# A change to a kernel

A Trainium2 kernel in raw Bass. Each change is traced through the code before it is run; then its result is given, and at the end why.

## The reference

~~~python
import numpy as np
import jax
import jax.numpy as jnp
def _softmax(x, axis=-1):
    return jax.nn.softmax(x, axis=axis)
def _gelu(x):
    return jax.nn.gelu(x, approximate=True)
def _silu(x):
    return jax.nn.silu(x)
def _sigmoid(x):
    return jax.nn.sigmoid(x)
def _layernorm(x, axis=-1, eps=1e-05):
    m = jnp.mean(x, axis=axis, keepdims=True)
    v = jnp.var(x, axis=axis, keepdims=True)
    return (x - m) / jnp.sqrt(v + eps)
def _scatter_add(tgt, idx, src, axis=0):
    return tgt.at[idx].add(src)
def _segment_sum(src, seg, n):
    return jax.ops.segment_sum(src, seg, n)
kernel_name = 'mk_seq_postln_d1_jaxref_r8_889007'
def setup_inputs(seed: int=0):
    np.random.seed(seed)
    _w = jnp.asarray
    def _L0_attn_setup():
        import jax, jax.numpy as jnp
        import numpy as np
        D_MODEL = 128
        N_HEADS = 16
        LAMBDA = 0.5
        EPS = 1e-09
        key = jax.random.key(seed)
        ks = jax.random.split(key, 5)
        B, L, D = (2, 256, D_MODEL)
        scale = 1.0 / np.sqrt(D)
        return {'x': jax.random.normal(ks[0], (B, L, D), dtype=jnp.float32), 'Wq': jax.random.normal(ks[1], (D, D), dtype=jnp.float32) * scale, 'bq': jnp.zeros((D,), dtype=jnp.float32), 'Wk': jax.random.normal(ks[2], (D, D), dtype=jnp.float32) * scale, 'bk': jnp.zeros((D,), dtype=jnp.float32), 'Wv': jax.random.normal(ks[3], (D, D), dtype=jnp.float32) * scale, 'bv': jnp.zeros((D,), dtype=jnp.float32), 'Wo': jax.random.normal(ks[4], (D, D), dtype=jnp.float32) * scale, 'bo': jnp.zeros((D,), dtype=jnp.float32)}
    _L0_attn_in = _L0_attn_setup()
    def _L0_ffn_setup():
        import jax, jax.numpy as jnp
        import numpy as np
        JITTER_EPS = 0.01
        def phi_routing(logits, jitter_eps=JITTER_EPS):
            m, sel = jax.lax.top_k(logits, 2)
            T, E = logits.shape
            m1 = m[:, :1]
            factor1 = jnp.maximum(jnp.abs(logits), m1)
            mask1 = (m1 - logits) / factor1 > 2.0 * jitter_eps
            p1 = jax.nn.softmax(jnp.where(mask1, -jnp.inf, logits), axis=-1)
            mult1 = jnp.take_along_axis(p1, sel[:, :1], axis=-1)
            m2 = m[:, 1:2]
            factor2 = jnp.maximum(jnp.abs(logits), m2)
            mask2 = (m2 - logits) / factor2 > 2.0 * jitter_eps
            drop_top1 = jnp.arange(E)[None, :] == sel[:, :1]
            p2 = jax.nn.softmax(jnp.where(mask2 | drop_top1, -jnp.inf, logits), axis=-1)
            mult2 = jnp.take_along_axis(p2, sel[:, 1:2], axis=-1)
            return (jnp.concatenate([mult1, mult2], axis=-1), sel)
        key = jax.random.key(seed)
        k = jax.random.split(key, 5)
        B, S, H, F, E = (1, 64, 128, 512, 8)
        return {'hidden_states': jax.random.normal(k[0], (B, S, H), jnp.float32), 'gate_w': jax.random.normal(k[1], (E, H), jnp.float32) * 0.02, 'w1': jax.random.normal(k[2], (E, F, H), jnp.float32) * 0.02, 'w2': jax.random.normal(k[3], (E, H, F), jnp.float32) * 0.02, 'w3': jax.random.normal(k[4], (E, F, H), jnp.float32) * 0.02}
    _L0_ffn_in = _L0_ffn_setup()
    _d = {'L0_attn_x': _L0_attn_in['x'], 'L0_attn_Wq': _L0_attn_in['Wq'], 'L0_attn_bq': _L0_attn_in['bq'], 'L0_attn_Wk': _L0_attn_in['Wk'], 'L0_attn_bk': _L0_attn_in['bk'], 'L0_attn_Wv': _L0_attn_in['Wv'], 'L0_attn_bv': _L0_attn_in['bv'], 'L0_attn_Wo': _L0_attn_in['Wo'], 'L0_attn_bo': _L0_attn_in['bo'], 'L0_ffn_gate_w': _L0_ffn_in['gate_w'], 'L0_ffn_w1': _L0_ffn_in['w1'], 'L0_ffn_w2': _L0_ffn_in['w2'], 'L0_ffn_w3': _L0_ffn_in['w3']}
    _x0 = _d['L0_attn_x']
    _d['L0_attn_x'] = jax.random.normal(jax.random.fold_in(jax.random.key(seed), 1), (16, 512, 128), dtype=_x0.dtype)
    del _x0
    return _d
def reference(L0_attn_x, L0_attn_Wq, L0_attn_bq, L0_attn_Wk, L0_attn_bk, L0_attn_Wv, L0_attn_bv, L0_attn_Wo, L0_attn_bo, L0_ffn_gate_w, L0_ffn_w1, L0_ffn_w2, L0_ffn_w3):
    def _L0_attn_ref(x, Wq, bq, Wk, bk, Wv, bv, Wo, bo):
        import jax, jax.numpy as jnp
        import numpy as np
        D_MODEL = 128
        N_HEADS = 16
        LAMBDA = 0.5
        EPS = 1e-09
        B, L, D = x.shape
        H = N_HEADS
        dk = D // H
        def heads(y):
            return y.reshape(B, L, H, dk).transpose(0, 2, 1, 3)
        Q = heads(x @ Wq.T + bq)
        K = heads(x @ Wk.T + bk)
        V = heads(x @ Wv.T + bv)
        scores = jnp.einsum('bhqd,bhkd->bhqk', Q, K) / jnp.sqrt(jnp.float32(dk))
        probs = jax.nn.softmax(scores, axis=-1)
        intervened = probs.at[:, :, :, 0].set(0.0)
        denom = jnp.clip(intervened.sum(axis=-1, keepdims=True), 1e-09, None)
        intervened = intervened / denom
        combined = probs + LAMBDA * (intervened - probs)
        attn_out = jnp.einsum('bhqk,bhkd->bhqd', combined, V)
        attn_out = attn_out.transpose(0, 2, 1, 3).reshape(B, L, D)
        return attn_out @ Wo.T + bo
    def _L0_ffn_ref(hidden_states, gate_w, w1, w2, w3):
        import jax, jax.numpy as jnp
        import numpy as np
        JITTER_EPS = 0.01
        def phi_routing(logits, jitter_eps=JITTER_EPS):
            m, sel = jax.lax.top_k(logits, 2)
            T, E = logits.shape
            m1 = m[:, :1]
            factor1 = jnp.maximum(jnp.abs(logits), m1)
            mask1 = (m1 - logits) / factor1 > 2.0 * jitter_eps
            p1 = jax.nn.softmax(jnp.where(mask1, -jnp.inf, logits), axis=-1)
            mult1 = jnp.take_along_axis(p1, sel[:, :1], axis=-1)
            m2 = m[:, 1:2]
            factor2 = jnp.maximum(jnp.abs(logits), m2)
            mask2 = (m2 - logits) / factor2 > 2.0 * jitter_eps
            drop_top1 = jnp.arange(E)[None, :] == sel[:, :1]
            p2 = jax.nn.softmax(jnp.where(mask2 | drop_top1, -jnp.inf, logits), axis=-1)
            mult2 = jnp.take_along_axis(p2, sel[:, 1:2], axis=-1)
            return (jnp.concatenate([mult1, mult2], axis=-1), sel)
        B, S, H = hidden_states.shape
        E = w1.shape[0]
        x = hidden_states.reshape(-1, H)
        logits = x @ gate_w.T
        routing_weights, selected = phi_routing(logits)
        T = x.shape[0]
        wte = jnp.zeros((T, E), x.dtype).at[jnp.arange(T)[:, None], selected].add(routing_weights)
        out = jnp.zeros_like(x)
        for e in range(E):
            h = jax.nn.silu(x @ w1[e].T) * (x @ w3[e].T)
            out = out + wte[:, e:e + 1] * (h @ w2[e].T)
        return out.reshape(B, S, H)
    x = L0_attn_x
    x = _layernorm(x + _L0_attn_ref(x, L0_attn_Wq, L0_attn_bq, L0_attn_Wk, L0_attn_bk, L0_attn_Wv, L0_attn_bv, L0_attn_Wo, L0_attn_bo), axis=-1)
    x = _layernorm(x + _L0_ffn_ref(x, L0_ffn_gate_w, L0_ffn_w1, L0_ffn_w2, L0_ffn_w3), axis=-1)
    return x
_drawn_inputs = setup_inputs
def setup_inputs(seed=0):
    import zlib
    import numpy as np
    out = dict(_drawn_inputs(seed))
    spreads = {'L0_attn_bq': (0.0, 0.756),
     'L0_attn_bk': (0.0, 0.8),
     'L0_attn_bv': (0.0, 0.1),
     'L0_attn_bo': (0.0, 0.1)}
    factors = {'L0_ffn_gate_w': 3.968, 'L0_ffn_w1': 3.481, 'L0_ffn_w2': 3.463, 'L0_ffn_w3': 3.464}
    for name, (base, spread) in spreads.items():
        noise = np.random.default_rng([zlib.crc32(name.encode()), seed]).standard_normal(out[name].shape)
        drawn = base * np.exp(spread * noise) if base else spread * noise
        out[name] = jnp.asarray(drawn.astype(out[name].dtype))
    for name, factor in factors.items():
        out[name] = (out[name] * factor).astype(out[name].dtype)
    return out
~~~

## The kernel

This version passes the check below. Parts that the changes do not touch are left out, as marked.

~~~python
from contextlib import ExitStack
import numpy as np
import concourse.bass as bass
from concourse import mybir
P = 128
NB, L, D = 16, 512, 128
NH = 16
DK = D // NH
NT = NB * L
QC = L // P
HG = 4
NG = NH // HG
# ... lines 13 to 16 left out
E, F = 8, 512
FC = F // P
HALVES = 2
TK = HALVES * P
REGION = NT + TK
TILES = 2 * NT // TK + E - 1
ROUTED = NB - 3
FIRST = 2 * ROUTED * L // TK - (E - 1)
ROW = 132
SKIP = 1 << 20
EPS = 1e-5
JITTER2 = 0.02
SCALE = float(1.0 / np.sqrt(np.float32(DK)))
BIG = 3.0e38
def layer(nc, xT, x, wqT, wkT, wvT, woT, bq, bk, bv, bo, gateT, w1T, w3T, w2T, out):
    f32, bf16, i32 = mybir.dt.float32, mybir.dt.bfloat16, mybir.dt.int32
    ALU, ACT, AXX = mybir.AluOpType, mybir.ActivationFunctionType, mybir.AxisListType.X
# ... lines 34 to 36 left out
    rows_d = nc.dram_tensor("rows_d", [E * REGION + E * TK, ROW], f32).ap()
# ... lines 38 to 42 left out
    with ctx:
        def sb(name, shape, dt=f32):
            return ctx.enter_context(nc.sbuf_tensor(name + "_sb", shape, dt))
        def sem(name):
            return ctx.enter_context(nc.semaphore(name))
# ... lines 48 to 63 left out
        full = [sb(f"full_{n}", [P, L]) for n in "qk"]
        qk_parts = [sb(f"{n}_parts", [P, PARTS, L], bf16) for n in "qk"]
# ... lines 66 to 70 left out
        TN = sb("TN", [P, NG, L // VW, VW])
        recips = sb("recips", [P, 2, NG * QC * HG])
        T1, T2 = (sb(n, [P, NG, L // VW, DK]) for n in ("T1", "T2"))
        attn = sb("attn", [P, L // VW, NG, DK])
        attnT = sb("attnT", [D, L])
        attn_out = sb("attn_out", [P, QC, D])
# ... lines 77 to 94 stand in the diff
        kept = sb("kept", [P, 2, QC, E])
        expd = sb("expd", [P, 2, QC, E])
# ... lines 97 to 104 stand in the diff
        f_meanvar = sb("final_meanvar", [P, 2, QC, 2])
        f_negmean, f_shift = sb("final_negmean", [P, 2, QC]), sb("final_shift", [P, 2, QC])
        f_vareps, f_rstd = sb("final_vareps", [P, 2, QC]), sb("final_rstd", [P, 2, QC])
        partition = sb("partition", [P, 1])
        tab = sb("tab", [1, 5, TILES])
        tabc = sb("tabc", [1, 7, E])
        tabi, end_i = sb("tabi", [1, E], i32), sb("end_i", [1, E], i32)
        row0_i = sb("row0_i", [1, TILES], i32)
        woff_i = sb("woff_i", [1, TILES], i32)
        def psum(name, banks):
            return ctx.enter_context(nc.psum_tensor(name, [P, banks, L], f32))
# ... lines 116 to 142 left out
        s_weights, s_weights_last = sem("weights"), 16 * 12
        s_const = sem("constants")
        s_ones, s_const_dve = sem("rows_of_ones"), sem("constants_dve")
        s_pool_const = sem("pool_constant")
        s_xT, s_x = [sem(f"xT_loaded{n}") for n in range(2)], sem("x_loaded")
        s_split, s_split_step = sem("qk_split"), sem("qk_split_step")
        s_parts_stored = [sem(f"{n}_parts_stored") for n in "qk"]
        s_qk_loaded, UNIT_LOADS = [sem(f"qk_loaded{n}") for n in range(2 * NG)], 16 * 2 * PARTS
        s_v_step = sem("values_without_key0")
        s_mx_ready, s_mx_done = sem("mx_ready"), sem("mx_done")
        s_m_split, s_m_split_step = sem("m_split"), sem("m_split_step")
        s_m_loaded = [sem(f"m_loaded{n}") for n in range(2)]
        s_ring_ready, s_ring_done = sem("ring_ready"), sem("ring_done")
# ... lines 156 to 164 stand in the diff
        s_w13, s_w2 = sem("expert_weights_in"), sem("expert_weights_out")
        s_xg = [sem(f"xg_loaded{n}") for n in range(RING)]
        s_xgt_ready, s_xgt = sem("xgt_ready"), sem("xgt_drained")
        s_up, s_lin, s_silu, s_h = sem("up_ready"), sem("lin_ready"), sem("silu_done"), sem("h_done")
        s_w_copied = sem("tile_weights_copied")
        s_y_ready, s_y = sem("y_ready"), sem("y_drained")
        s_y_out = [sem(f"y_scattered{n}") for n in range(YRING)]
        s_f_in = [sem(f"final_loaded{n}") for n in range(FRING)]
        s_f_step, s_f_var, s_f_rstd = sem("final_step"), sem("final_var"), sem("final_rstd")
        s_f_shift, s_f_sum, s_zeroed = sem("final_shift"), sem("final_sum"), sem("y_zeroed")
        s_f_norm_dve, s_f_norm_act = sem("final_norm_dve"), sem("final_norm_act")
        s_f_stored = [sem(f"final_stored{n}") for n in range(FRING)]
        UNITS, STEPS = NB * NG, 2 * QC
        PERIODS = range(-3 * NG, NB * NG)
        def is_unit(u):
            return 0 <= u < UNITS
        def is_seq(b):
# ... lines 182 to 188 stand in the diff
                if is_unit(p):
                    ring_at["st", p, 2 * k] = ring_count
                    ring_at["st", p, 2 * k + 1] = ring_count + 1
                    ring_count += 2
                if k == 1 and is_unit(p + 1):
                    ring_at["mT", p + 1] = ring_count
                    ring_count += 1
                if (p % NG, k) in BEHIND:
                    name, off = BEHIND[p % NG, k]
                    if is_seq(p // NG + off):
                        ring_at[name, p // NG + off] = ring_count
                        ring_count += 1
        TAIL_RING = {(1, 1): ("px", NB - 2), (3, 0): ("wo", NB - 1), (5, 1): ("xt", NB - 1),
                     (6, 0): ("gl", NB - 1), (8, 1): ("px", NB - 1)}
        TAIL = ring_count
        for what in TAIL_RING.values():
            ring_at[what] = ring_count
# ... lines 206 to 211 left out
            return s_xg[t % RING], 16 * (t // RING + 1)
        def rows_out(t):
            return s_y_out[t % YRING], 16 * HALVES * (t // YRING + 1)
        def is_tile(t):
# ... lines 216 to 222 stand in the diff
            def load_xT(b):
                if is_seq(b - 2):
                    sp.wait_ge(s_ring_ready, ring_at["v", b - 2] + 1)
                sp.dma_start(xT_sb[b % 2][:, :], xT[:, b * L:(b + 1) * L]).then_inc(s_xT[b % 2], 16)
# ... lines 227 to 234 left out
            sp.dma_start(bv_sb[:, :], bv.to_broadcast([P, D])).then_inc(s_weights, 16)
            sp.dma_start(bo_sb[:, :], bo.to_broadcast([P, D])).then_inc(s_weights, 16)
# ... lines 237 to 247 left out
            def load_qk(u):
# ... lines 249 to 252 left out
                if is_unit(u - 2 * NG):
                    sp.wait_ge(s_ring_ready, ring_at["st", u - 2 * NG, 15] + 1)
# ... lines 255 to 259 left out
                for a in range(PARTS):
                    rows = slice(PARTS * DK * a, PARTS * DK * (a + 1))
                    sp.dma_start(QS[b % 2][rows, HG * g:HG * (g + 1), :],
                                 stored_q[a].unsqueeze(1).to_broadcast([DK, PARTS, HG * L])).then_inc(s_loaded, 16)
# ... lines 264 to 272 left out
            def zero_y(b):
                sp.dma_start(y_b[b], padrow[:, 0:D].unsqueeze(1).to_broadcast([P, QC, D])).then_inc(s_zeroed, 16)
# ... lines 275 to 277 left out
            for p in PERIODS:
# ... lines 279 to 281 left out
                if p == UNITS - NG + 1:
                    sp.wait_ge(s_ring_ready, ring_at["st", UNITS - NG - 1, 15] + 1)
# ... lines 284 to 302 left out
            def pad_ends():
                sp.wait_ge(s_ends, 1)
                for e in range(E):
                    end = sp.value_load(end_i[0:1, e:e + 1], min_val=0, max_val=E * REGION - TK)
                    sp.dma_start(rows_d[bass.ds(end, TK), :].rearrange("(w p) r -> p w r", w=HALVES),
                                 padrow[:, :].unsqueeze(1).to_broadcast([P, HALVES, ROW])).then_inc(s_pad, 16)
            load_x(NB - 1)
            sp.wait_ge(s_scattered, SPARE + SENT * ROUTED)
            sp.wait_ge(s_tab_done, 1)
            sp.wait_ge(s_pv_ready, UNITS - NG)
            for t in range(TILES):
                if t == RING:
                    sp.wait_ge(s_ring_ready, ring_at["st", UNITS - 1, 15] + 1)
# ... lines 316 to 321 left out
                elif t == FIRST:
                    sp.wait_ge(s_scattered, SPARE + SENT * NB)
                    sp.wait_ge(s_pad, 16 * E)
                    sp.wait_ge(s_tab_done, 2)
# ... lines 326 to 352 left out
        def _(pe):
            def ring_bank(*what):
                n = ring_at[what]
                if n >= 3:
                    pe.wait_ge(s_ring_done, n - 2 if n < TAIL else n)
# ... lines 358 to 371 left out
            def scores(u, i):
                b, g = divmod(u, NG)
                h, c = HG * g + i // QC, i % QC
                bank = ring_bank("st", u, i)
# ... lines 376 to 379 left out
            def values(u, c):
                b, g = divmod(u, NG)
                if c == 0:
                    if u > 0:
                        pe.wait_ge(s_acc_drained, u)
                    pe.wait_ge(s_ring_done, ring_at["st", u, 15] + 1)
# ... lines 386 to 391 left out
            def negmax_to_rows(u):
                bank = ring_bank("mT", u)
# ... lines 394 to 396 left out
            def behind(name, b):
                bank = ring_bank(name, b)
# ... lines 399 to 416 left out
                elif name == "gl":
                    pe.wait_ge(s_ring_done, ring_at["xt", b] + 1)
# ... lines 419 to 421 left out
                elif name == "px":
                    pe.wait_ge(s_rt, RT * b + 12)
# ... lines 424 to 469 left out
            def tile_down(t):
                if t == FIRST:
                    pe.wait_ge(s_tab_done, 2)
# ... lines 473 to 490 left out
            pe.wait_ge(s_tab_done, 1)
            pe.wait_ge(s_ring_done, TAIL)
# ... lines 493 to 506 left out
        def _(act):
            act.wait_ge(s_weights, s_weights_last)
            nc.scalar.activation(woh_sb[:, :], wo_sb[:, :], ACT.Copy, scale=0.5).then_inc(s_const, 1)
            def ring_bank(*what):
                act.wait_ge(s_ring_ready, ring_at[what] + 1)
                return bank_of(ring_at[what])
            def exp_chunk(u, i):
                if i == 0 and u >= 2:
                    act.wait_ge(s_pv_ready, u - 1)
                nc.scalar.activation(PT[u % 2][:, i // QC, i % QC, :], ring_bank("st", u, i),
                                     ACT.Exp, scale=SCALE).then_inc(s_ring_done, 1)
            def negmax_rows(u):
                if u >= 2:
                    act.wait_ge(s_m_split, u - 1)
                nc.scalar.activation(negmax[u % 2][:, :], ring_bank("mT", u)[0:HG * QC, 0:P], ACT.Copy)\
                  .then_inc(s_ring_done, 1)
            def behind(name, b):
                bank = ring_bank(name, b)
                if name in ("q", "k"):
                    which = int(name == "k")
                    if b > 0:
                        act.wait_ge(s_split, 2 * b - 1 + which)
# ... lines 529 to 535 stand in the diff
                                                bank.rearrange("p (c h d) -> p c h d", c=QC, h=NH), ACT.Copy)
                elif name == "wo":
                    if b > 0:
                        act.wait_ge(s_ysum, b)
                    done = nc.scalar.activation(attn_out[:, :, :], bank.rearrange("p (c d) -> p c d", c=QC), ACT.Copy)
                elif name == "xt":
                    done = nc.scalar.activation(xnT[:, :, :], bank.rearrange("p (c q) -> p c q", c=QC), ACT.Copy)
# ... lines 543 to 556 stand in the diff
                for k in range(STEPS):
                    if is_unit(p):
                        exp_chunk(p, 2 * k)
                        exp_chunk(p, 2 * k + 1)
                    if k == 1 and is_unit(p + 1):
                        negmax_rows(p + 1)
                    if (g, k) in BEHIND:
                        name, off = BEHIND[g, k]
                        if is_seq(b + off):
                            behind(name, b + off)
                    if (g, k) == (1, 1) and is_seq(b - 2):
                        routing_exp(b - 2)
            def copy_weights(t):
                if t >= 2:
                    act.wait_ge(s_lin, t - 1)
                if t == FIRST:
                    act.wait_ge(s_tab_done, 2)
                expert = act.value_load(woff_i[0:1, t:t + 1], min_val=0, max_val=(E - 1) * F)
                for to, held in ((W1T, W1), (W3T, W3)):
                    nc.scalar.activation(to[t % 2], held[:, bass.ds(expert, F)], ACT.Copy).then_inc(s_w_copied, 1)
# ... lines 577 to 580 left out
            act.wait_ge(s_tab_done, 1)
# ... lines 582 to 609 left out
        def _(dve):
            V = nc.vector
            step_of = [0]
            def cst(ins):
                step_of[0] += 1
                ins.then_inc(s_const_dve, 1)
                dve.wait_ge(s_const_dve, step_of[0])
# ... lines 617 to 623 stand in the diff
                cst(V.memset(VE[n][:, :, :, 2 * DK], 1.0))
                cst(V.memset(VE[n][:, :, :, 2 * DK + 1], 1.0))
                cst(V.tensor_scalar(VE[n][:, 0, :, 2 * DK + 1], VE[n][:, 0, :, 2 * DK + 1], notkey0[:, 0:1],
                                    None, ALU.mult))
            def maxima(u, k):
                n = STEPS * u + k
                if k == 0 and u >= 2:
                    dve.wait_ge(s_ring_ready, ring_at["mT", u - 2] + 1)
                dve.wait_ge(s_mx_ready, n + 1)
                V.tensor_reduce(rowmax[u % 2][:, 2 * k:2 * k + 2], mx_ps[n % 2][:, :, :], axis=AXX, op=ALU.max,
                                negate=True).then_inc(s_mx_done, 1)
            def sums_by_query(u):
                b, g = divmod(u, NG)
                if g == 0 and b > 0:
                    dve.wait_ge(s_norm, NORM * b)
# ... lines 639 to 643 left out
            def reciprocals(b):
# ... lines 645 to 648 left out
                dve.wait_ge(s_norm, NORM * b + 1)
                V.reciprocal(r2, r2).then_inc(s_norm, 1)
            def attn_to_rows(b):
                dve.wait_ge(s_norm, NORM * (b + 1))
                if b > 0:
                    dve.wait_ge(s_ring_ready, ring_at["wo", b - 1] + 1)
                V.transpose(attnT[:, :], attn[:, :, :, :].rearrange("p c g d -> p (c g d)")).then_inc(s_at, 1)
            def ln_stats(b):
                dve.wait_ge(s_ysum, b + 1)
                for c in range(QC):
                    V.bn_stats(stats[:, c, :], ysum[:, c, :]).then_inc(s_ln, 1)
            def ln_moments(b):
# ... lines 661 to 764 stand in the diff
                ins.then_inc(s_tab, 1)
                dve.wait_ge(s_tab, step_of_tab[0])
            cnt, tiles, cum, taken, move, upto = (tabc[:, n, :] for n in range(6))
            tile_no, expert, row0, woff = (tab[:, n, :] for n in range(4))
            def whole_tiles(n):
                tb(V.tensor_copy(tabi[:, :], n))
                tb(V.tensor_scalar(tabi[:, :], tabi[:, :], TK.bit_length() - 1, None, ALU.logical_shift_right))
                tb(V.tensor_copy(tiles, tabi[:, :]))
            def running_sum():
                tb(V.tensor_copy(cum[:, 0:1], tiles[:, 0:1]))
                for e in range(1, E):
                    tb(V.tensor_tensor(cum[:, e:e + 1], cum[:, e - 1:e], tiles[:, e:e + 1], ALU.add))
            def tile_table(first, last):
# ... lines 778 to 782 left out
                tb(V.tensor_tensor(ge, tile_no[:, 0:last - first].unsqueeze(2).to_broadcast([1, last - first, E]),
                                   by_tile(cum), ALU.is_ge))
                tb(V.tensor_reduce(expert[:, which], ge, axis=AXX, op=ALU.add))
                tb(V.tensor_tensor(gn, ge, by_tile(move), ALU.mult))
                tb(V.tensor_reduce(no, gn, axis=AXX, op=ALU.add))
                tb(V.tensor_tensor(no, tile_no[:, 0:last - first], no, ALU.add))
                if first > 0:
                    tb(V.tensor_tensor(no, no, taken[:, 0:1].to_broadcast([1, last - first]), ALU.add))
                tb(V.tensor_scalar(row0[:, which], expert[:, which], float(REGION), None, ALU.mult))
                tb(V.scalar_tensor_tensor(out=row0[:, which], in0=no, scalar=float(TK), in1=row0[:, which],
                                          op0=ALU.mult, op1=ALU.add))
                tb(V.tensor_copy(row0_i[:, which], row0[:, which]))
                tb(V.tensor_scalar(woff[:, which], expert[:, which], float(E - 1), float(F), ALU.min, ALU.mult))
# ... lines 796 to 801 stand in the diff
                tb(V.tensor_scalar(move, tiles, -1.0, None, ALU.mult))
                tile_table(0, FIRST)
                tb(V.tensor_scalar(upto, cum, float(FIRST), None, ALU.min))
# ... lines 805 to 811 stand in the diff
                running_sum()
            def rest_by_tile():
                tb(V.tensor_scalar(move[:, E - 1:E], taken[:, E - 1:E], -1.0, None, ALU.mult))
                tb(V.tensor_tensor(move[:, 0:E - 1], taken[:, 1:E], taken[:, 0:E - 1], ALU.subtract))
                tb(V.tensor_tensor(move, move, tiles, ALU.subtract))
# ... lines 817 to 840 left out
            def tail(t):
                if t == 0:
                    sums_by_query(UNITS - 2)
                    route(NB - 2, 0)
                    route(NB - 2, 1)
                elif t == 1:
                    sums_by_query(UNITS - 1)
                    reciprocals(NB - 1)
                    route(NB - 2, 2)
                    route(NB - 2, 3)
                elif t == 2:
                    route(NB - 2, 4)
                    attn_to_rows(NB - 1)
# ... lines 854 to 860 stand in the diff
                    ln_apply(NB - 1)
# ... lines 862 to 873 stand in the diff
                if is_tile(t - 1):
                    dve.wait_ge(s_y_ready, t)
                    if t - 1 >= YRING:
                        dve.wait_ge(*rows_out(t - 1 - YRING))
                    for w in range(HALVES):
                        at = TK * ((t - 1) % 2) + D * w
                        last = V.tensor_scalar(YO[(t - 1) % YRING][:, w, :], y_ps[:, at:at + D],
                                               XG[(t - 1) % RING][:, w, D + 1:D + 2], None, ALU.mult)
                    last.then_inc(s_y, 1)
                if is_tile(t):
                    dve.wait_ge(s_silu, t + 1)
                    dve.wait_ge(s_lin, t + 1)
                    V.tensor_tensor(HH[t % 2], lin_ps, SG[t % 2], ALU.mult).then_inc(s_h, 1)
            def final_stats(b):
# ... lines 888 to 898 left out
                V.tensor_scalar(f_negmean[:, n, :], f_meanvar[:, n, :, 0], -1.0, None, ALU.mult).then_inc(s_f_var, 1)
# ... lines 900 to 914 left out
        def _(pool):
            G = nc.gpsimd
            step_of = [0]
            def cst(ins):
                step_of[0] += 1
                ins.then_inc(s_pool_const, 1)
                pool.wait_ge(s_pool_const, step_of[0])
# ... lines 922 to 941 left out
            G.memset(rank[:, :], 0.0).then_inc(s_const, 5)
            def split_negmax(u):
                pool.wait_ge(s_ring_done, ring_at["mT", u] + 1)
                if u >= 2:
                    pool.wait_ge(s_m_loaded[u % 2], 16 * MR * (u // 2))
                G.tensor_copy(negmax_parts[u % 2][:, 0, :], negmax[u % 2][:, :]).then_inc(s_m_split_step, 1)
                pool.wait_ge(s_m_split_step, u + 1)
                G.tensor_tensor(negmax_parts[u % 2][:, 1, :], negmax[u % 2][:, :], negmax_parts[u % 2][:, 0, :],
                                ALU.subtract).then_inc(s_m_split, 1)
            def split_qk(b, which):
                n = 2 * b + which
                exact, parts = full[which], qk_parts[which]
                pool.wait_ge(s_ring_done, ring_at["qk"[which], b] + 1)
                if b > 0:
                    pool.wait_ge(s_parts_stored[which], 16 * b)
                G.tensor_copy(parts[:, 0, :], exact[:, :]).then_inc(s_split_step, 1)
                pool.wait_ge(s_split_step, 3 * n + 1)
                G.tensor_tensor(exact[:, :], exact[:, :], parts[:, 0, :], ALU.subtract).then_inc(s_split_step, 1)
                pool.wait_ge(s_split_step, 3 * n + 2)
                G.tensor_copy(parts[:, 1, :], exact[:, :]).then_inc(s_split_step, 1)
                pool.wait_ge(s_split_step, 3 * n + 3)
                G.tensor_tensor(parts[:, 2, :], exact[:, :], parts[:, 1, :], ALU.subtract).then_inc(s_split, 1)
            def values_without_key0(b):
                VEb = VE[b % 2]
                pool.wait_ge(s_ring_done, ring_at["v", b] + 1)
                if b == 0:
                    pool.wait_ge(s_weights, s_weights_last)
                G.tensor_tensor(VEb[:, :, :, 0:DK], VEb[:, :, :, DK:2 * DK],
                                bv_sb[:, :].rearrange("p (h d) -> p h d", h=NH).unsqueeze(1)
                                           .to_broadcast([P, QC, NH, DK]), ALU.add).then_inc(s_v_step, 1)
                pool.wait_ge(s_v_step, 3 * b + 1)
                G.tensor_scalar(VEb[:, 0, :, DK:2 * DK], VEb[:, 0, :, 0:DK], notkey0[:, 0:1], None,
                                ALU.mult).then_inc(s_v_step, 1)
                G.tensor_copy(VEb[:, 1:QC, :, DK:2 * DK], VEb[:, 1:QC, :, 0:DK]).then_inc(s_v_step, 1)
            def normalise(b):
# ... lines 977 to 981 left out
                pool.wait_ge(s_norm, NORM * b + 3)
                G.tensor_tensor(by_head(T1), SUMS[:, :, 0:DK], per_head(0), ALU.mult).then_inc(s_norm, 1)
                G.tensor_tensor(by_head(T2), SUMS[:, :, DK:2 * DK], per_head(1), ALU.mult).then_inc(s_norm, 1)
                pool.wait_ge(s_norm, NORM * b + 5)
                if b > 0:
                    pool.wait_ge(s_at, b)
                G.tensor_tensor(attn[:, :, :, :].rearrange("p c g d -> p g c d"), T1[:, :, :, :], T2[:, :, :, :],
                                ALU.add).then_inc(s_norm, 1)
            def add_bo(b):
# ... lines 991 to 993 left out
                G.tensor_tensor(x_sb[:, :, :], x_sb[:, :, :],
                                bo_sb[:, :].unsqueeze(1).to_broadcast([P, QC, D]), ALU.add).then_inc(s_xb, 1)
            def residual(b):
                pool.wait_ge(s_ring_done, ring_at["wo", b] + 1)
                pool.wait_ge(s_xb, b + 1)
                if b > 0:
# ... lines 1000 to 1020 stand in the diff
                        padrow[:, :].unsqueeze(1).to_broadcast([P, E * HALVES, ROW])).then_inc(s_scattered, 16)
            for p in PERIODS:
                b, g = divmod(p, NG)
                if g == 3 and is_seq(b - 1):
# ... lines 1025 to 1027 left out
                if g == 0:
                    if is_seq(b - 3):
                        scatter(b - 3, 0)
                    if is_seq(b - 1):
                        add_bo(b - 1)
                    if is_seq(b + 2):
                        split_qk(b + 2, 0)
# ... lines 1035 to 1040 stand in the diff
                        split_qk(b + 2, 1)
                if g == 2:
                    if is_seq(b - 1):
                        residual(b - 1)
                    if is_seq(b + 1):
                        values_without_key0(b + 1)
                if g == 3:
                    if is_seq(b - 1):
                        send_x(b - 1)
            def tail(t):
                b = NB - 1
                if t == 0:
                    pool.wait_ge(*rows_in(0))
                    for s in range(2):
                        scatter(b - 2, s)
# ... lines 1056 to 1061 stand in the diff
                    inverse_deviation(b)
                elif t == 5:
# ... lines 1064 to 1071 stand in the diff
                if t < 2:
                    pool.wait_ge((s_x1_stored, s_zeroed)[t], 16 * (NB - 1))
                else:
                    if t in (FIRST, FIRST + 1):
                        pool.wait_ge((s_x1_stored, s_zeroed)[t % 2], 16 * NB)
                    pool.wait_ge(*rows_out(t - 2))
                for w in range(HALVES):
                    G.indirect_dma_start((x1_d, y_d)[t % 2], bass.IndirectOffsetOnAxis(
                        ap=XG[t % RING][:, w, D:D + 1].bitcast(i32), axis=0), YO[t % YRING][:, w, :], None,
                        bounds_check=NT - 1, oob_is_err=False, compute_op=ALU.add).then_inc(s_y_out[t % YRING], 16)
            def final_sum(b):
                x1 = X1[b % FRING]
                pool.wait_ge(s_f_in[b % FRING], 16 * 2 * (b // FRING + 1))
                G.tensor_tensor(x1, x1, Y0[b % FRING], ALU.add).then_inc(s_f_sum, 1)
            final_sum(0)
            for b in range(NB):
# ... lines 1088 to 1093 left out
                G.tensor_tensor(f_rstd[:, b % 2, :], f_vareps[:, b % 2, :], minushalf[:, :],
                                ALU.pow).then_inc(s_f_rstd, 1)
                pool.wait_ge(s_f_rstd, b + 1)
                G.tensor_tensor(f_shift[:, b % 2, :], f_negmean[:, b % 2, :], f_rstd[:, b % 2, :],
                                ALU.mult).then_inc(s_f_shift, 1)
# ... lines 1099 to 1128 left out
~~~

## The check

Each version is built for the chip and then run in the instruction-level simulator with its race detector on. The run must end, and the outputs must be finite and agree with the reference within bounds. A version can fail by a data race, a semaphore race, a deadlock, NaN or inf, wrong values, a read of memory that it has not written, or a refusal by the build. The simulator fills memory that was never written with NaN and refuses most reads of bytes that still belong to an earlier tile.

## Change 1, to the kernel above

~~~diff
--- before.py
+++ after.py
@@ -77,18 +77,17 @@
         ysum = sb("ysum", [P, QC, D])
         stats = sb("stats", [P, QC, 6])
         meanvar = sb("meanvar", [P, QC, 2])
-        vareps, minushalf, rstd = (sb(n, [P, QC]) for n in ("vareps", "minushalf", "rstd"))
+        minushalf, rstd = (sb(n, [P, QC]) for n in ("minushalf", "rstd"))
         xn = sb("xn", [P, QC, D])
         xnT = sb("xnT", [D, QC, P])
-        logits = sb("logits", [P, QC, E])
+        LL = sb("logits", [P, 2, QC, E])
         rev = sb("rev", [P, QC, E])
         eoff = sb("eoff", [P, E])
-        top = [sb(f"top{n}", [P, QC]) for n in range(2)]
-        eqm = sb("eqm", [P, QC, E])
+        top = sb("top", [P, 2, QC])
         rank = sb("rank", [P, QC])
         H = sb("H", [P, 2, QC, E])
         Hs = sb("Hs", [P, QC, E])
-        l2 = sb("l2", [P, QC, E])
+        place = sb("place", [P, QC, E])
         dist = sb("dist", [P, 2, QC, E])
         absl = sb("absl", [P, QC, E])
         factor = sb("factor", [P, 2, QC, E])
@@ -97,8 +96,7 @@
         wsum = sb("wsum", [P, 2, QC])
         prefix = sb("prefix", [P, 2, QC, E])
         offs = sb("offs", [P, QC + 1, E])
-        posf = sb("posf", [P, 2, QC])
-        pos = sb("pos", [P, 2, QC], i32)
+        pos = [sb(f"pos{n}", [P, 2, QC], i32) for n in range(2)]
         dest = sb("dest", [P, 2, QC])
         XE = [sb(f"sent{n}", [P, QC, 2, ROW]) for n in range(2)]
         padrow = sb("padrow", [P, ROW])
@@ -156,9 +154,9 @@
         s_pv_ready, s_acc_drained = sem("pv_ready"), sem("acc_drained")
         s_norm, s_at = sem("norm_step"), sem("attn_transposed")
         s_xb, s_ysum = sem("x_plus_bo"), sem("residual_sum")
-        s_ln, s_var, s_rstd = sem("ln_step"), sem("vareps_done"), sem("rstd_done")
+        s_ln, s_rstd = sem("ln_step"), sem("rstd_done")
         s_xn, s_x1_stored = sem("xn_done"), sem("x1_stored")
-        s_rt, s_expd = sem("route_step"), sem("expd_done")
+        s_rt, s_expd, s_offs = sem("route_step"), sem("expd_done"), sem("offsets_step")
         s_sent_step, s_scattered = sem("sent_x"), sem("scattered")
         s_tab, s_tab_done = sem("table_step"), sem("table_done")
         s_ends, s_pad = sem("expert_ends"), sem("padding_stored")
@@ -182,7 +180,7 @@
             return 0 <= b < NB
         BEHIND = {(1, 2): ("px", -2), (1, 3): ("v", 1), (2, 2): ("wo", -1),
                   (3, 1): ("q", 3), (3, 4): ("xt", -1), (3, 5): ("k", 3), (3, 6): ("gl", -1)}
-        ROUTE = {(0, 1): 0, (0, 3): 1, (0, 5): 2, (0, 7): 3, (1, 3): 4, (2, 1): 5, (3, 5): 6}
+        ROUTE = {(0, 1): 0, (0, 3): 1, (0, 5): 2, (0, 7): 3, (1, 3): 4, (2, 1): 5}
         ring_at, ring_count = {}, 0
         for p in PERIODS:
             for k in range(STEPS):
@@ -216,7 +214,7 @@
             return 0 <= t < TILES
         SPARE, SENT = 16, 16 * 2 * QC
         HALF = QC // 2
-        NORM, LN, RT = 6, 2 * QC, 33
+        NORM, LN, RT, SENT_STEPS, OFFS = 6, 2 * QC, 20, 4, QC + 1
         block = ctx.enter_context(nc.Block())
         @block.sync
         def _(sp):
@@ -529,7 +527,7 @@
                     done = nc.scalar.activation(full[which][:, :], bank, ACT.Identity, bias=(bq_sb, bk_sb)[which][:, 0:1])
                 elif name == "v":
                     if b == 0:
-                        act.wait_ge(s_const_dve, 11)
+                        act.wait_ge(s_const_dve, 10)
                     if b >= 2:
                         act.wait_ge(s_pv_ready, NG * (b - 1))
                     done = nc.scalar.activation(VE[b % 2][:, :, :, DK:2 * DK],
@@ -543,14 +541,14 @@
                 elif name == "gl":
                     if b > 0:
                         act.wait_ge(s_rt, RT * b)
-                    done = nc.scalar.activation(logits[:, :, :],
+                    done = nc.scalar.activation(LL[:, 0, :, :],
                                                 bank[:, 0:QC * E].rearrange("p (c e) -> p c e", c=QC), ACT.Copy)
                 elif name == "px":
                     done = nc.scalar.activation(prefix[:, :, :, :], bank[:, 0:2 * QC * E]
                                                 .rearrange("p (s c e) -> p s c e", s=2, c=QC), ACT.Copy)
                 done.then_inc(s_ring_done, 1)
             def routing_exp(b):
-                act.wait_ge(s_rt, RT * b + 14)
+                act.wait_ge(s_rt, RT * b + 8)
                 nc.scalar.activation(expd[:, :, :, :], dist[:, :, :, :], ACT.Exp, scale=-1.0).then_inc(s_expd, 1)
             for p in PERIODS:
                 b, g = divmod(p, NG)
@@ -617,7 +615,6 @@
             for n in range(2):
                 V.memset(KS[n][64:P, :, :], 1.0).then_inc(s_ones, 1)
             dve.wait_ge(s_const, 6)
-            cst(V.tensor_copy(offs[:, 0, :], eoff[:, :]))
             for n in range(2):
                 cst(V.memset(XE[n][:, :, :, :], 0.0))
                 cst(V.memset(VE[n][:, :, :, :], 0.0))
@@ -661,104 +658,82 @@
                 for c in range(QC):
                     dve.wait_ge(s_ln, LN * b + c + QC)
                     V.bn_aggr(meanvar[:, c, :], stats[:, c, :]).then_inc(s_ln, 1)
-                dve.wait_ge(s_ln, LN * (b + 1))
-                if b > 0:
-                    dve.wait_ge(s_rstd, b)
-                V.tensor_scalar_add(vareps[:, :], meanvar[:, :, 1], EPS).then_inc(s_var, 1)
             def ln_apply(b):
-                dve.wait_ge(s_rstd, b + 1)
+                dve.wait_ge(s_rstd, 2 * (b + 1))
                 if b > 0:
                     dve.wait_ge(s_x1_stored, 16 * b)
                     dve.wait_ge(s_ring_ready, ring_at["xt", b - 1] + 1)
-                    dve.wait_ge(s_sent_step, 2 * b)
+                    dve.wait_ge(s_sent_step, SENT_STEPS * b)
                 for c in range(QC):
                     last = V.tensor_scalar(xn[:, c, :], ysum[:, c, :], meanvar[:, c, 0:1], rstd[:, c:c + 1],
                                            ALU.subtract, ALU.mult)
                 last.then_inc(s_xn, 1)
             H1, H2 = H[:, 0, :, :], H[:, 1, :, :]
+            L1, L2 = LL[:, 0, :, :], LL[:, 1, :, :]
             def per_chunk(x):
-                return x[:, :].unsqueeze(2).to_broadcast([P, QC, E])
+                return x.unsqueeze(2).to_broadcast([P, QC, E])
+            def per_choice(x):
+                return x.unsqueeze(1).to_broadcast([P, 2, QC, E])
             def route(rb, part):
                 par = rb % 2
                 def rt(n):
                     dve.wait_ge(s_rt, RT * rb + n)
+                def best(s, step):
+                    V.tensor_reduce(top[:, s, :], LL[:, s, :, :], axis=AXX, op=ALU.max).then_inc(s_rt, 1)
+                    rt(step + 1)
+                    V.scalar_tensor_tensor(out=dist[:, s, :, :], in0=LL[:, s, :, :], scalar=-1.0,
+                                           in1=per_chunk(top[:, s, :]), op0=ALU.mult, op1=ALU.add).then_inc(s_rt, 1)
+                def first_of_best(s, step):
+                    rt(step)
+                    V.scalar_tensor_tensor(out=absl[:, :, :], in0=dist[:, s, :, :], scalar=0.0, in1=rev[:, :, :],
+                                           op0=ALU.is_equal, op1=ALU.mult).then_inc(s_rt, 1)
+                    rt(step + 1)
+                    V.tensor_reduce(rank[:, :], absl[:, :, :], axis=AXX, op=ALU.max).then_inc(s_rt, 1)
                 if part == 0:
                     dve.wait_ge(s_ring_done, ring_at["gl", rb] + 1)
-                    V.tensor_reduce(top[0][:, :], logits[:, :, :], axis=AXX, op=ALU.max).then_inc(s_rt, 1)
-                    rt(1)
-                    V.tensor_tensor(eqm[:, :, :], logits[:, :, :], per_chunk(top[0]), ALU.is_equal).then_inc(s_rt, 1)
-                    rt(2)
-                    V.tensor_tensor(absl[:, :, :], eqm[:, :, :], rev[:, :, :], ALU.mult).then_inc(s_rt, 1)
-                    rt(3)
-                    V.tensor_reduce(rank[:, :], absl[:, :, :], axis=AXX, op=ALU.max).then_inc(s_rt, 1)
+                    best(0, 0)
+                    first_of_best(0, 2)
                 elif part == 1:
                     rt(4)
-                    V.tensor_tensor(H1, absl[:, :, :], per_chunk(rank), ALU.is_equal).then_inc(s_rt, 1)
+                    V.tensor_tensor(H1, absl[:, :, :], per_chunk(rank[:, :]), ALU.is_equal).then_inc(s_rt, 1)
                     rt(5)
-                    V.scalar_tensor_tensor(out=l2[:, :, :], in0=H1, scalar=-BIG, in1=logits[:, :, :],
+                    V.scalar_tensor_tensor(out=L2, in0=H1, scalar=-BIG, in1=L1,
                                            op0=ALU.mult, op1=ALU.add).then_inc(s_rt, 1)
                     rt(6)
-                    V.tensor_reduce(top[1][:, :], l2[:, :, :], axis=AXX, op=ALU.max).then_inc(s_rt, 1)
-                    rt(7)
-                    V.tensor_tensor(eqm[:, :, :], l2[:, :, :], per_chunk(top[1]), ALU.is_equal).then_inc(s_rt, 1)
+                    best(1, 6)
                 elif part == 2:
-                    rt(8)
-                    V.tensor_tensor(absl[:, :, :], eqm[:, :, :], rev[:, :, :], ALU.mult).then_inc(s_rt, 1)
-                    rt(9)
-                    V.tensor_reduce(rank[:, :], absl[:, :, :], axis=AXX, op=ALU.max).then_inc(s_rt, 1)
+                    first_of_best(1, 8)
                     rt(10)
-                    V.tensor_tensor(H2, absl[:, :, :], per_chunk(rank), ALU.is_equal).then_inc(s_rt, 1)
+                    V.tensor_tensor(H2, absl[:, :, :], per_chunk(rank[:, :]), ALU.is_equal).then_inc(s_rt, 1)
                     rt(11)
                     V.tensor_tensor(Hs[:, :, :], H1, H2, ALU.add).then_inc(s_rt, 1)
                 elif part == 3:
-                    V.scalar_tensor_tensor(out=dist[:, 0, :, :], in0=logits[:, :, :], scalar=-1.0,
-                                           in1=per_chunk(top[0]), op0=ALU.mult, op1=ALU.add).then_inc(s_rt, 1)
-                    V.scalar_tensor_tensor(out=dist[:, 1, :, :], in0=l2[:, :, :], scalar=-1.0,
-                                           in1=per_chunk(top[1]), op0=ALU.mult, op1=ALU.add).then_inc(s_rt, 1)
-                    V.scalar_tensor_tensor(out=absl[:, :, :], in0=logits[:, :, :], scalar=-1.0,
-                                           in1=logits[:, :, :], op0=ALU.mult, op1=ALU.max).then_inc(s_rt, 1)
-                    rt(15)
-                    for s in range(2):
-                        V.tensor_tensor(factor[:, s, :, :], absl[:, :, :], per_chunk(top[s]), ALU.max)\
-                         .then_inc(s_rt, 1)
-                    rt(17)
+                    V.tensor_tensor(factor[:, :, :, :], per_choice(L1),
+                                    top[:, :, :].unsqueeze(3).to_broadcast([P, 2, QC, E]), ALU.max)\
+                     .then_inc(s_rt, 1)
+                    rt(13)
                     V.scalar_tensor_tensor(out=kept[:, :, :, :], in0=factor[:, :, :, :], scalar=JITTER2,
                                            in1=dist[:, :, :, :], op0=ALU.mult, op1=ALU.is_ge).then_inc(s_rt, 1)
                 elif part == 4:
-                    rt(18)
+                    rt(14)
                     dve.wait_ge(s_expd, rb + 1)
                     V.tensor_tensor(factor[:, :, :, :], kept[:, :, :, :], expd[:, :, :, :], ALU.mult)\
                      .then_inc(s_rt, 1)
-                    rt(19)
+                    rt(15)
                     V.tensor_reduce(wsum[:, :, :], factor[:, :, :, :], axis=AXX, op=ALU.add).then_inc(s_rt, 1)
-                    rt(20)
+                    rt(16)
                     if is_seq(rb - 2):
                         dve.wait_ge(s_scattered, SPARE + SENT * (rb - 1))
                     V.reciprocal(XE[par][:, :, :, D + 1].rearrange("p c s -> p s c"), wsum[:, :, :])\
                      .then_inc(s_rt, 1)
-                    V.tensor_copy(XE[par][:, :, :, D].bitcast(i32).rearrange("p c s -> p s c"), dest[:, :, :])\
+                else:
+                    dve.wait_ge(s_offs, OFFS * (rb + 1))
+                    V.tensor_tensor(place[:, :, :], prefix[:, 0, :, :], offs[:, 0:QC, :], ALU.add).then_inc(s_rt, 1)
+                    rt(18)
+                    V.tensor_tensor(factor[:, :, :, :], H[:, :, :, :], per_choice(place[:, :, :]), ALU.mult)\
                      .then_inc(s_rt, 1)
-                    rt(22)
-                    V.tensor_scalar_add(dest[:, :, :], dest[:, :, :], float(L)).then_inc(s_rt, 1)
-                elif part == 5:
-                    dve.wait_ge(s_ring_done, ring_at["px", rb] + 1)
-                    for c in range(QC):
-                        rt(23 + c)
-                        V.tensor_tensor(offs[:, c + 1, :], offs[:, c, :], prefix[:, 1, c, :], ALU.add)\
-                         .then_inc(s_rt, 1)
-                else:
-                    rt(27)
-                    V.tensor_tensor(l2[:, :, :], prefix[:, 0, :, :], offs[:, 0:QC, :], ALU.add).then_inc(s_rt, 1)
-                    rt(28)
-                    for s in range(2):
-                        V.tensor_tensor(factor[:, s, :, :], H[:, s, :, :], l2[:, :, :], ALU.mult).then_inc(s_rt, 1)
-                    rt(30)
-                    if is_seq(rb - 1):
-                        dve.wait_ge(s_scattered, SPARE + SENT * rb)
-                    V.tensor_reduce(posf[:, :, :], factor[:, :, :, :], axis=AXX, op=ALU.add).then_inc(s_rt, 1)
-                    V.tensor_copy(offs[:, 0, :], offs[:, QC, :]).then_inc(s_rt, 1)
-                    rt(32)
-                    V.tensor_copy(pos[:, :, :], posf[:, :, :]).then_inc(s_rt, 1)
+                    rt(19)
+                    V.tensor_reduce(pos[par][:, :, :], factor[:, :, :, :], axis=AXX, op=ALU.max).then_inc(s_rt, 1)
             step_of_tab = [0]
             def tb(ins):
                 step_of_tab[0] += 1
@@ -796,6 +771,7 @@
                 V.tensor_copy(woff_i[:, which], woff[:, which]).then_inc(s_tab_done, 1)
             def first_tables():
                 dve.wait_ge(s_parts_stored[0], 16 * NB)
+                dve.wait_ge(s_offs, OFFS * ROUTED + 1)
                 tb(V.tensor_tensor(cnt, offs[0:1, 0, :], eoff[0:1, :], ALU.subtract))
                 whole_tiles(cnt)
                 running_sum()
@@ -805,7 +781,7 @@
                 tb(V.tensor_copy(taken[:, 0:1], upto[:, 0:1]))
                 tb(V.tensor_tensor(taken[:, 1:E], upto[:, 1:E], upto[:, 0:E - 1], ALU.subtract))
             def rest_by_expert():
-                tb(V.tensor_tensor(cnt, offs[0:1, 0, :], eoff[0:1, :], ALU.subtract))
+                tb(V.tensor_tensor(cnt, offs[0:1, QC, :], eoff[0:1, :], ALU.subtract))
                 tb(V.tensor_scalar_add(cnt, cnt, float(TK - 1)))
                 whole_tiles(cnt)
                 tb(V.tensor_tensor(tiles, tiles, taken, ALU.subtract))
@@ -854,7 +830,6 @@
                 elif t == 3:
                     route(NB - 2, 5)
                 elif t == 4:
-                    route(NB - 2, 6)
                     ln_stats(NB - 1)
                     ln_moments(NB - 1)
                 elif t == 5:
@@ -862,12 +837,12 @@
                 elif t in (7, 8):
                     route(NB - 1, 2 * (t - 7))
                     route(NB - 1, 2 * (t - 7) + 1)
-                elif t in (9, 10, 11):
+                elif t in (9, 10):
                     route(NB - 1, t - 5)
+                elif t == 11:
+                    V.tensor_copy(end_i[:, :], offs[0:1, QC, :]).then_inc(s_ends, 1)
+                    rest_by_expert()
                 elif t == 12:
-                    V.tensor_copy(end_i[:, :], offs[0:1, 0, :]).then_inc(s_ends, 1)
-                    rest_by_expert()
-                elif t == 13:
                     rest_by_tile()
             for t in range(TILES + 1):
                 tail(t)
@@ -1000,21 +975,39 @@
                     pool.wait_ge(s_xn, b)
                 G.tensor_tensor(ysum[:, :, :], attn_out[:, :, :], x_sb[:, :, :], ALU.add).then_inc(s_ysum, 1)
             def inverse_deviation(b):
-                pool.wait_ge(s_var, b + 1)
+                pool.wait_ge(s_ln, LN * (b + 1))
                 if b > 0:
                     pool.wait_ge(s_xn, b)
-                G.tensor_tensor(rstd[:, :], vareps[:, :], minushalf[:, :], ALU.pow).then_inc(s_rstd, 1)
+                G.tensor_scalar(rstd[:, :], meanvar[:, :, 1], EPS, None, ALU.add).then_inc(s_rstd, 1)
+                pool.wait_ge(s_rstd, 2 * b + 1)
+                G.tensor_tensor(rstd[:, :], rstd[:, :], minushalf[:, :], ALU.pow).then_inc(s_rstd, 1)
             def send_x(b):
                 pool.wait_ge(s_xn, b + 1)
                 if b >= 2:
                     pool.wait_ge(s_scattered, SPARE + SENT * (b - 1))
                 for s in range(2):
                     G.tensor_copy(XE[b % 2][:, :, s, 0:D], xn[:, :, :]).then_inc(s_sent_step, 1)
+                G.tensor_copy(XE[b % 2][:, :, :, D].bitcast(i32).rearrange("p c s -> p s c"), dest[:, :, :])\
+                 .then_inc(s_sent_step, 1)
+                pool.wait_ge(s_sent_step, SENT_STEPS * b + 3)
+                G.tensor_scalar(dest[:, :, :], dest[:, :, :], float(L), None, ALU.add).then_inc(s_sent_step, 1)
+            def count_rows(b):
+                pool.wait_ge(s_ring_done, ring_at["px", b] + 1)
+                if b > 0:
+                    pool.wait_ge(s_rt, RT * (b - 1) + 18)
+                if b == ROUTED + 1:
+                    pool.wait_ge(s_tab_done, 1)
+                if b > 0:
+                    pool.wait_ge(s_offs, OFFS * b)
+                G.tensor_copy(offs[:, 0, :], offs[:, QC, :] if b > 0 else eoff[:, :]).then_inc(s_offs, 1)
+                for c in range(QC):
+                    pool.wait_ge(s_offs, OFFS * b + 1 + c)
+                    G.tensor_tensor(offs[:, c + 1, :], offs[:, c, :], prefix[:, 1, c, :], ALU.add).then_inc(s_offs, 1)
             def scatter(b, s):
-                pool.wait_ge(s_rt, RT * b + 33)
-                pool.wait_ge(s_sent_step, 2 * (b + 1))
+                pool.wait_ge(s_rt, RT * (b + 1))
+                pool.wait_ge(s_sent_step, SENT_STEPS * (b + 1))
                 for c in range(QC):
-                    G.indirect_dma_start(rows_d, bass.IndirectOffsetOnAxis(ap=pos[:, s, c:c + 1], axis=0),
+                    G.indirect_dma_start(rows_d, bass.IndirectOffsetOnAxis(ap=pos[b % 2][:, s, c:c + 1], axis=0),
                                          XE[b % 2][:, c, s, :], None).then_inc(s_scattered, 16)
             r = E * REGION
             G.dma_start(rows_d[r:r + E * TK, :].rearrange("(e p) w -> p e w", p=P),
@@ -1035,6 +1028,8 @@
                 if g == 1:
                     if is_seq(b - 1):
                         normalise(b - 1)
+                    if is_seq(b - 2):
+                        count_rows(b - 2)
                     if is_seq(b - 3):
                         scatter(b - 3, 1)
                     if is_seq(b + 2):
@@ -1056,6 +1051,8 @@
                     add_bo(b)
                 elif t == 1:
                     normalise(b)
+                elif t == 2:
+                    count_rows(b - 1)
                 elif t == 3:
                     residual(b)
                 elif t == 4:
@@ -1064,8 +1061,10 @@
                     send_x(b)
                 elif t in (6, 7):
                     scatter(b - 1, t - 6)
-                elif t in (12, 13):
-                    scatter(b, t - 12)
+                elif t == 9:
+                    count_rows(b)
+                elif t in (11, 12):
+                    scatter(b, t - 11)
             for t in range(TILES):
                 tail(t)
                 pool.wait_ge(s_y, t + 1)
~~~

### Trace

1. Diff inventory.
- Buffers: `vareps`, `logits`, `top[0/1]`, `eqm`, `l2`, `posf` go. `LL` [P,2,QC,E], `top` [P,2,QC], `place` and two `pos` buffers come.
- Semaphores: `s_var` goes, `s_offs` comes. `RT` 33→20, `SENT_STEPS`=4, `OFFS`=QC+1=5.
- `ROUTE` loses part 6. The ACT wait on `s_const_dve` goes 11→10, because the `offs` seed leaves DVE.
- ACT: `gl` writes `LL[:,0]`, and `routing_exp` waits +8.
- DVE: `ln_moments` loses the eps add. `route` is rewritten, with `factor` built without `absl`. `first_tables` gains a wait, and `rest_by_expert` and `end_i` read `offs[QC]`.
- Pool: `inverse_deviation` adds eps. `send_x` writes the index column and steps `dest`. `count_rows` is new. `scatter` uses `pos[b % 2]`. The tail is rescheduled.

2. Constants. For each n in range(2), the printed `cst` calls are XE memset, VE memset, two memsets of ones and one tensor_scalar: 5. Twice that is 10, and with the removed copy it was 11. The new wait of 10 is exact.

3. `s_rt` by hand for one sequence.
- Part 0: top 1, dist 2, absl 3, rank 4. Part 1: H1 5, L2 6, top 7, dist 8. Part 2: absl 9, rank 10, H2 11, Hs 12.
- Part 3: factor 13, kept 14. Part 4: factor 15, wsum 16, reciprocal 17. Part 5: place 18, factor 19, pos 20.
- The total is 20 = RT. PE's `RT * b + 12` still means Hs is done, and `RT * b + 8` means both halves of `dist` are written. Only DVE increments this semaphore.

4. Can `dist` be overwritten while ACT still reads it? `best(0, 0)` of rb+1 follows part 4 of rb on the same queue, and that part waited `s_expd, rb + 1`. The reads are over. `LL[:,0]` is rewritten by `gl` after `RT * b`, past all of route b-1.

5. `s_offs` and `count_rows`. b=0: the copy of `eoff` gives 1, and the four adds wait 1, 2, 3, 4 and end at 5. b=1: it waits 5 and `s_rt` ≥ 18 (place of sequence 0 has read `offs`), and ends at 10. b=15: it waits 75 and ends at 80. Part 5 waits `OFFS * (rb + 1)`, so it reads `offs` only when complete. `prefix` is rewritten by `px` only after +12 of the next sequence. That DVE count lies behind part 5 of the previous one, which itself waited for `s_offs`. No overlap here.

6. The tables. `first_tables` waits 5*13+1 = 66, the copy of the running total into `offs[0]` in `count_rows(13)`. That total holds sequences 0 to 12, the 13 routed. `count_rows(14)`, where b == ROUTED+1, waits `s_tab_done, 1` before overwriting `offs[0]`. The tail's `count_rows(15)` precedes the reads of `offs[QC]` at t=11, which follow `route(NB - 1, 5)` at t=10 with its wait of 80. Where `first_tables` is called is left out. The printed order shows no cycle.

7. `send_x`. Two copies of xn, the index copy and the `dest` add make 4. The add waits `4b + 3`, so the index copy is finished. Does the next `send_x` read `dest` before that add lands? `ln_apply(b+1)` waits `SENT_STEPS * (b+1)` before incrementing `s_xn`, and `send_x(b+1)` waits for that. Ordered.

8. `pos[par]` is rewritten by part 5 of rb. Part 4 of rb on the same engine waited `SPARE + SENT * (rb - 1)`, which is all scatters through rb-2, the last user of that parity. The reduction is now max over H*place, with one nonnegative nonzero entry per row at most. This gives the same place number, below 2^24, where the Trainium skill says fp32 integer conversion stays exact.

9. `inverse_deviation` waits `LN * (b + 1)`, so the variance is written. `rstd` is overwritten after `s_xn, b`. The pow waits `2b + 1`, and `ln_apply` waits `2(b + 1)`. The removed `s_var` wait is replaced by `s_ln`. Every operand is in SBUF, where GpSimd can reach it.

10. New shapes. `per_choice(L1)` is [P,2,QC,E] with a zero step in the choice dim, three free dims. `values_without_key0` already uses a three-free-dim operand with a broadcast. `top` with `unsqueeze(3)` is [P,2,QC,E]. The shapes agree.

11. Values in part 3. The reference has `factor1 = jnp.maximum(jnp.abs(logits), m1)`. The old code formed `absl` as max(-l, l), then took the max with top. The new line is `V.tensor_tensor(factor[...], per_choice(L1), top..., ALU.max)`: max(l, m) without the absolute value. Is that equivalent?
- With m > 0 and l < 0, the reference ratio exceeds 1 when |l| > m, so the entry is masked. The new test compares 0.02*m with m - l > m and masks it too. With m > 0 and l > 0 nothing differs. So for positive m the change is harmless.
- With m < 0, every undropped l ≤ m, so max(l, m) = m, which is negative.

12. The negative case with numbers. Take choice 1 with m2 = -0.1. At its own expert `dist` = -l + m2 = 0. `kept` is `factor*JITTER2 >= dist`: -0.002 >= 0 is 0. Other undropped experts have dist > 0 and the same factor: 0. The expert of choice 0 has L2 near -3e38, so dist is near 3e38 and kept is 0. The whole row is empty. In part 4, `factor = kept * expd` is 0 everywhere, `wsum` is 0, and `V.reciprocal(XE[par][:, :, :, D + 1]..., wsum)` gives inf.

13. Does m < 0 occur in the inputs? Logits are layernormed rows times a gate of zero-mean normals with spread 0.02*3.968 = 0.079 over 128 inputs: about ±0.9, centred near zero. Treated as eight nearly independent signs, m2 < 0 has chance 9/256 and m1 < 0 chance 1/256. Over 8192 tokens that is roughly 290 and 30 rows. The case is effectively certain.

14. Is inf stopped later? `XG[...][:, w, D + 1:D + 2]` multiplies `y_ps` in the loop over tiles, after `tail(t)`, giving inf or NaN in `YO`, which is accumulated into `x1_d` or `y_d` and then normalised. No printed clamp stands between the reciprocal and this multiply.

15. Weighing. The synchronisation counts close: `s_rt` 20, `s_offs` 5 and `s_sent_step` 4 per sequence. No race or cycle follows from the printed lines. The certain fault is the lost absolute value in `factor`, which empties the kept set wherever the best logit of a choice is negative. The forecast is a reciprocal of zero, with inf or NaN appearing on the way to the output.

Verdict before the run: it produces NaN or inf (chance of passing: 4 in 100).

### Result

The version produced NaN or inf.

~~~text
NonfiniteError: sent0_sb has 1 nonfinite elements, 0.005918560606060606%
~~~

## Trying a fix

Steps 11 and 12 found it. The one nonfinite element in `sent0_sb` fits an infinite reciprocal in column `D + 1`: 0.0059186% is 1/16896, and 16896 is 128 x 132, one scattered block `XE[b % 2][:, c, s, :]`. The factor must have its magnitude back.

~~~diff
--- before.py
+++ after.py
@@ -709,7 +709,8 @@
                     V.tensor_tensor(Hs[:, :, :], H1, H2, ALU.add).then_inc(s_rt, 1)
                 elif part == 3:
-                    V.tensor_tensor(factor[:, :, :, :], per_choice(L1),
-                                    top[:, :, :].unsqueeze(3).to_broadcast([P, 2, QC, E]), ALU.max)\
-                     .then_inc(s_rt, 1)
+                    for s in range(2):
+                        last = V.scalar_tensor_tensor(out=factor[:, s, :, :], in0=L1, scalar=-1.0,
+                                                      in1=per_chunk(top[:, s, :]), op0=ALU.mult, op1=ALU.max)
+                    last.then_inc(s_rt, 1)
                     rt(13)
                     V.scalar_tensor_tensor(out=kept[:, :, :, :], in0=factor[:, :, :, :], scalar=JITTER2,
~~~

For each eligible logit l <= m, max(|l|, m) equals max(-l, m), so the chosen expert keeps a nonnegative factor against distance 0 and `wsum` is positive. The expert dropped from choice 1 stays masked by its distance near 3e38. Operand shapes match the `dist` instructions. Only the second instruction increments `s_rt`, as in `ln_apply`, so step 13 and `RT` of 20 hold. A hidden fault in the `offs` or `pos` hand-offs remains a smaller risk. Chance of passing: 88 in 100.

The patched version passed the check.

The run confirms that the sign-flipped logit in the factor is enough: the outputs are finite and agree with the reference. The patch cures the fault and adds no wait. It gives up the single instruction for both choices in `factor` and keeps the rest of the change. No other printed place shows the slip. That `RT` stays 20 is confirmed too; the patched version was not run on a chip.

## Why change 1 failed

The rule comes from the reference's `factor1 = jnp.maximum(jnp.abs(logits), m1)`: the tolerance of the mask is a magnitude, so the best entry, at distance 0, passes its own test and `wsum` is at least exp(0) = 1. Before the change `absl` protected this.

A chip would be harmed as well: the mask is empty by arithmetic, so the weight is wrong on any machine (not run).

The trace in hindsight. The forecast was right. Steps 11 to 13 decided it, and they hold. The recounts agree: 20 increments of `s_rt`, 5 of `s_offs` and 4 of `s_sent_step` per sequence; 66 = 5 × 13 + 1; 8192 × 9/256 = 288 and 8192/256 = 32. Step 13 is an estimate from near-independent signs, and the message bears out that such rows occur. Step 14 followed the bad value through `YO` into `x1_d` or `y_d`; the check stopped earlier, at the rows sent. Step 6 rested partly on the left-out call of `first_tables`; the patched version, with the same waits, passes in the simulator.

To carry over. When a rewrite drops an intermediate such as `absl` from a masking threshold, work the test by hand with a negative maximum, and check that the best entry still passes its own mask before its sum is inverted.
